# A change to a kernel

A Trainium2 kernel in Tile for eight cores. Each change is traced through the code before it is run; then its result is given, and at the end why.

## The inputs

From the reference program:

~~~python
kernel_name = 'mk_macaron_d1_jaxref_r8_f661d2'
_drawn_inputs = setup_float32
def setup_float32(seed: int=0):
    np.random.seed(seed)
    _w = jnp.asarray
    def _L0_attn_setup():
        import jax, jax.numpy as jnp
        import numpy as np
        W_SEG = 256
        R = 4
        H = 16
        key = jax.random.key(0)
        k0, k1, k2 = jax.random.split(key, 3)
        B, S, Hid = (2, 1024, 128)
        X = jax.random.normal(k0, (B, S, Hid), dtype=jnp.float32)
        Wq = jax.random.normal(k1, (Hid, Hid), dtype=jnp.float32) * 0.02
        bq = jnp.zeros((Hid,), jnp.float32)
        Wkv = jax.random.normal(k2, (Hid, 2 * Hid), dtype=jnp.float32) * 0.02
        bkv = jnp.zeros((2 * Hid,), jnp.float32)
        return {'X': X, 'Wq': Wq, 'bq': bq, 'Wkv': Wkv, 'bkv': bkv}
    _L0_attn_in = _L0_attn_setup()
    def _L0_ffn_setup():
        import jax, jax.numpy as jnp
        import numpy as np
        B, S, D, H, E = (4, 256, 128, 512, 8)
        key = jax.random.key(0)
        ks = jax.random.split(key, 8)
        s_d = 1.0 / np.sqrt(D)
        s_h = 1.0 / np.sqrt(H)
        return {'x': jax.random.normal(ks[0], (B, S, D), dtype=jnp.float32), 'gate_w': jax.random.uniform(ks[1], (E, D), jnp.float32, -s_d, s_d), 'gate_b': jax.random.uniform(ks[2], (E,), jnp.float32, -s_d, s_d), 'w1': jax.random.uniform(ks[3], (E, H, D), jnp.float32, -s_d, s_d), 'b1': jax.random.uniform(ks[4], (E, H), jnp.float32, -s_d, s_d), 'w2': jax.random.uniform(ks[5], (E, D, H), jnp.float32, -s_h, s_h), 'b2': jax.random.uniform(ks[6], (E, D), jnp.float32, -s_h, s_h)}
    _L0_ffn_in = _L0_ffn_setup()
    _d = {'L0_attn_X': _L0_attn_in['X'], 'L0_attn_Wq': _L0_attn_in['Wq'], 'L0_attn_bq': _L0_attn_in['bq'], 'L0_attn_Wkv': _L0_attn_in['Wkv'], 'L0_attn_bkv': _L0_attn_in['bkv'], 'L0_ffn_gate_w': _L0_ffn_in['gate_w'], 'L0_ffn_gate_b': _L0_ffn_in['gate_b'], 'L0_ffn_w1': _L0_ffn_in['w1'], 'L0_ffn_b1': _L0_ffn_in['b1'], 'L0_ffn_w2': _L0_ffn_in['w2'], 'L0_ffn_b2': _L0_ffn_in['b2']}
    _x0 = _d['L0_attn_X']
    _d['L0_attn_X'] = jax.random.normal(jax.random.fold_in(jax.random.key(0), 1), (32, 256, 128), dtype=_x0.dtype)
    del _x0
    return _d
def setup_float32(seed=0):
    import zlib
    import numpy as np
    out = dict(_drawn_inputs(seed))
    spreads = {'L0_attn_bq': (0.0, 0.8), 'L0_attn_bkv': (0.0, 0.1)}
    factors = {'L0_attn_Wq': 8.0, 'L0_attn_Wkv': 2.919}
    for name, (base, spread) in spreads.items():
        noise = np.random.default_rng([zlib.crc32(name.encode()), seed]).standard_normal(out[name].shape)
        drawn = base * np.exp(spread * noise) if base else spread * noise
        out[name] = jnp.asarray(drawn.astype(out[name].dtype))
    for name, factor in factors.items():
        out[name] = (out[name] * factor).astype(out[name].dtype)
    return out
def setup_inputs():
    return {k: jnp.asarray(v).astype(jnp.bfloat16) for k, v in setup_float32(0).items()}
~~~

## The kernel

This version passes the check below. Parts that the changes do not touch are left out, as marked.

~~~python
import random
import concourse.bass as bass
import concourse.tile as tile
from concourse import mybir
from concourse.libnrt import (
    TRN2_NUM_CORES_PER_NODE,
    PhysicalAddress,
    get_dma_mask_from_physical,
    logical_to_physical_core_id,
)
BF = mybir.dt.bfloat16
F16 = mybir.dt.float16
F32 = mybir.dt.float32
ALU = mybir.AluOpType
ACTF = mybir.ActivationFunctionType
AX = mybir.AxisListType
EPS = 1e-5
BIG = 1024.0
PE, ACT, DVE, POOL = "PE", "ACT", "DVE", "POOL"
HOP = 0.19
SAME = {PE: 0.0, ACT: 0.13, DVE: 0.13, POOL: 0.13}
CAPS = {"h": 4, "y": 2}
BIAS = 6.0
TRIES = 100
BANKS = 7
WINDOW, PHASE, COLUMNS, RATE = 3.4133, 8.85, 3350, 1950
SLOW, FIRST = 1.625, 0.8125
FILL, FILL_SLACK, FILL_TO = 128, 0.1, 4200
def input_shard_spec():
    return {"L0_attn_X": (("core_a", "core_b", "hbm"), None, None)}
# ... lines 31 to 34 left out
    def __init__(self, name, shape, dt, cls=""):
        self.name, self.shape, self.dt, self.cls = name, shape, dt, cls
        self.t = self.bank = None
        self.ops = 0
class Planner:
    def __init__(self):
        self.ops, self.writer, self.readers, self.bias = [], {}, {}, 0.0
        self.arrive = {}
        self.goals = []
    def ext(self, key, t):
        self.arrive[key] = t
    def op(self, costs, fn, r=(), w=(), cols=0, lat=0.0):
        o = Op()
        o.lat = lat
        o.cols = cols
        o.fill = 0
        o.costs, o.fn, o.bias, o.users, o.ready = costs, fn, self.bias, [], 0.0
        o.idx = len(self.ops)
        deps = set()
        o.vs = []
        for k in list(r) + list(w):
            v = k[0] if isinstance(k, tuple) else k
            if isinstance(v, V) and v not in o.vs:
                o.vs.append(v)
                v.ops += 1
        for k in r:
            if k in self.arrive:
                o.ready = max(o.ready, self.arrive[k])
            if k in self.writer:
                deps.add(self.writer[k])
        for k in w:
            if k in self.writer:
                deps.add(self.writer[k])
            deps.update(self.readers.get(k, ()))
        for k in r:
            self.readers.setdefault(k, []).append(o)
        for k in w:
            self.writer[k] = o
            self.readers[k] = []
        deps.discard(o)
        o.deps = deps
        for d in deps:
            d.users.append(o)
        self.ops.append(o)
# ... lines 79 to 93 left out
        def clock(t):
            k = int((t + PHASE) / WINDOW)
            if not k or cols[k - 1] < COLUMNS:
                return SLOW
            return 1.0 if k > 1 and cols[k - 2] >= COLUMNS else FIRST
# ... lines 99 to 174 left out
    def emit(self, ps, order, fill=None):
        for o in order:
            for _ in range(o.fill if fill else 0):
                fill()
            for v in o.vs:
                if v.t is None:
                    v.t = ps.tile(v.shape, v.dt, name=v.name, tag=f"bank{v.bank}")
            o.fn(o.eng)
class K:
    def __init__(self, tc, ins, outs):
        self.tc, self.nc, self.ins, self.out = tc, tc.nc, ins, outs[0]
        nc = self.nc
        self.E = {PE: nc.tensor, ACT: nc.scalar, DVE: nc.vector, POOL: nc.gpsimd}
        self.p = Planner()
    def copy_op(self, eng, dst, src):
        if eng == ACT:
            self.nc.scalar.copy(dst, src)
        else:
            self.on(eng, self.E[eng].tensor_copy(dst, src))
    def on(self, eng, ins):
        if eng == POOL:
            self.late = ins
    def loads(self, cp):
        nc, ins, p = self.nc, self.ins, self.p
        t = lambda shape, dt, name: cp.tile(shape, dt, name=name)
# ... lines 200 to 216 left out
        def load_w1(i):
            nc.sync.dma_start_transpose(
                out=self.w1t[:, i * 2048:(i + 1) * 2048].rearrange("p (o r) -> p o r", o=1),
                in_=w1[i * 2048:(i + 1) * 2048, :])
# ... lines 221 to 244 left out
    def consts(self, cp):
        nc, p = self.nc, self.p
        t = lambda shape, dt, name: cp.tile(shape, dt, name=name)
        imp = dict(allow_small_or_imprecise_dtypes=True)
        op = p.op
        p.bias = 100.0
# ... lines 251 to 253 left out
        self.ident = t([128, 128], BF, "ident")
        op({POOL: 0.25}, sel(self.ident[:], [[-1, 128]], ALU.is_equal, 0, 1), r=["ones"], w=["ident"])
        self.identf = t([128, 128], F32, "identf")
        op({POOL: 0.24}, lambda e: nc.gpsimd.tensor_copy(self.identf[:], self.ident[:]), r=["ident"], w=["identf"])
        self.eps = t([128, 1], F32, "eps")
        op({DVE: 0.02}, lambda e: nc.vector.memset(self.eps[:], EPS), w=["eps"])
        gs = t([8, 1], F32, "gs")
        op({DVE: 0.2}, lambda e: nc.vector.tensor_reduce(gs[:], self.gw[:], AX.X, ALU.add), r=["gw"], w=["gs"])
        op({DVE: 0.07}, lambda e: nc.vector.tensor_scalar(gs[:], gs[:], 1.0 / 128, None, ALU.mult), r=["gs"],
           w=["gs"])
        gcn = t([8, 128], F32, "gcn")
        op({DVE: 0.2}, lambda e: nc.vector.tensor_scalar(gcn[:], self.gw[:], gs[:], None, ALU.subtract),
           r=["gs", "gw"], w=["gcn"])
        pc = V("pc", [128, 8], F32)
# ... lines 268 to 272 left out
        op({DVE: 0.08}, lambda e: nc.vector.tensor_tensor(out=self.gwl[:], in0=pc.t[:], in1=self.gwh[:],
                                                          op=ALU.subtract), r=[pc, "gwh"], w=["gwl"])
        self.gb = t([128, 8], F32, "gbf")
        op({DVE: 0.07}, lambda e: nc.vector.tensor_copy(self.gb[:], self.gb16[:]), r=["gb16"], w=["gb"])
        self.xh = [t([128, 4, 128], BF, f"xh{b}") for b in range(2)]
        for b in range(2):
            op({DVE: 0.02}, lambda e, b=b: nc.vector.memset(self.xh[b][:, :, 127:128], 1.0), w=[f"xh1{b}"])
            op({DVE: 0.05}, lambda e, b=b: nc.vector.memset(self.x1[b][:, 512:544], 0.0), w=[f"x1pad{b}"])
        p.bias = 40.0
        self.U = t([128, 128], BF, "U")
        op({POOL: 0.25}, sel(self.U[:], [[1, 128]], ALU.is_gt, 0, -1), r=["ones"], w=["U"])
        op({POOL: 0.12}, lambda e: nc.gpsimd.iota(self.brow[0:1, 1408:1440].rearrange("p (t e) -> p t e", t=4),
                                                  [[0, 4], [64, 8]], base=0, channel_multiplier=0, **imp),
           r=["brow0"], w=["base"])
        self.iota = t([128, 512], F16, "iota")
        op({POOL: 0.5}, lambda e: nc.gpsimd.iota(self.iota[:], [[1, 512]], base=int(-BIG), channel_multiplier=0,
                                                 **imp), w=["iota"])
        r127 = t([128, 128], BF, "r127")
        op({POOL: 0.25}, sel(r127[:], [[0, 128]], ALU.is_equal, -127, 1), r=["ones"], w=["r127"])
        self.cm = t([128, 128], BF, "cm")
        op({DVE: 0.14}, lambda e: nc.vector.tensor_tensor(out=self.cm[:], in0=self.ident[:], in1=r127[:],
                                                          op=ALU.subtract), r=["ident", "r127"], w=["cm"])
        self.slotid = t([128, 8], F32, "slotid")
        for u in range(2):
            op({POOL: 0.1}, lambda e, u=u: nc.gpsimd.iota(self.slotid[64 * u:64 * u + 64, :], [[64, 8]],
                                                          base=int(-BIG), channel_multiplier=1, **imp),
               w=[("slotid", u)])
        self.ident16 = t([128, 128], F16, "ident16")
        op({DVE: 0.1}, lambda e: nc.vector.tensor_copy(self.ident16[:], self.ident[:]), r=["ident"], w=["ident16"])
        p.bias = BIAS
        for e in range(8):
            v = V("w1c", [128, 512], F32, "h")
# ... lines 305 to 309 left out
    def attn_consts(self, cp):
        nc, p = self.nc, self.p
        op = p.op
        p.bias = 0.0
        t = lambda shape, dt, name: cp.tile(shape, dt, name=name)
        self.wp = t([128, 3, 128], BF, "wp")
# ... lines 316 to 319 left out
        for i, (base, cmp, sg) in enumerate(((0, ALU.is_ge, 1), (8, ALU.is_gt, -1))):
            op({POOL: 0.14}, lambda e, i=i, base=base, cmp=cmp, sg=sg: nc.gpsimd.affine_select(
                out=m16[:].rearrange("p r h -> p h r"),
                in_=(m16[:].rearrange("p r h -> p h r") if i else
                     self.ones[:, 0:16].rearrange("p (h r) -> p h r", h=4)),
                pattern=[[-8 * sg, 4], [-32 * sg, 4]], compare_op=cmp, fill=0.0, base=base, channel_multiplier=sg),
               r=["ones", "m16"] if i else ["ones"], w=["m16b" if i else "m16"])
        op({DVE: 0.1}, lambda e: nc.vector.tensor_reduce(self.hm[:], m16[:].rearrange("p r h -> p h r"), AX.X, ALU.add),
           r=["m16b"], w=["hm"])
        for i in range(3):
            for nm, dst, src in (("wqkv", self.wp, self.wq[:] if i == 0 else self.wkv[:, i * 128 - 128:i * 128]),
                                 ("bqkv", self.bp, self.brow[:, i * 128:(i + 1) * 128])):
                op({POOL: 0.24}, lambda e, i=i, dst=dst, src=src: nc.gpsimd.tensor_copy(
                    dst[:, i, :].rearrange("p (r k d) -> p r k d", **perm),
                    src.rearrange("p (k r d) -> p r k d", **perm)), r=[nm], w=[("wbp", nm, i)])
        pq = V("pq", [128, 2], F32)
        def f(e):
            for i in range(2):
                nc.tensor.matmul(pq.t[:, i:i + 1], lhsT=self.bp[:, i, :], rhs=self.ones[:, 0:1], start=True, stop=True)
        op({PE: 0.1}, f, r=[("wbp", "bqkv", 0), ("wbp", "bqkv", 1), "ones"], w=[pq])
        self.bqk = t([128, 2], F32, "bqk")
        op({DVE: 0.08}, lambda e: nc.vector.tensor_scalar(self.bqk[:, 0:1], pq.t[:, 0:1], float(8 ** -0.5), None,
                                                          ALU.mult), r=[pq], w=["bqk0"])
        op({DVE: 0.08}, lambda e: nc.vector.tensor_copy(self.bqk[:, 1:2], pq.t[:, 1:2]), r=[pq], w=["bqk1"])
        self.bkm = t([128, 4], F32, "bkm")
        op({DVE: 0.08}, lambda e: nc.vector.tensor_scalar(self.bkm[:], self.hm[:], self.bqk[:, 1:2], None, ALU.mult),
           r=["hm", "bqk1"], w=["bkm"])
        df = [t([8, 128], BF, f"df{i}") for i in range(2)]
        for i in range(2):
            op({POOL: 0.25}, lambda e, i=i: nc.gpsimd.affine_select(
                out=df[i][:], in_=self.ones[0:8, :], pattern=[[0, 4], [1, 32]], compare_op=ALU.is_equal, fill=0.0,
                base=-i, channel_multiplier=-1), r=["ones"], w=[f"df{i}"])
        op({DVE: 0.12}, lambda e: nc.vector.tensor_tensor(out=df[0][:], in0=df[0][:], in1=df[1][:], op=ALU.subtract),
           r=["df0", "df1"], w=["df"])
        self.thr = t([128, 1], F32, "thr")
        for i in range(4):
            op({POOL: 0.1}, lambda e, i=i: nc.gpsimd.iota(
                self.thr[32 * i:32 * i + 32, :], [[0, 1]], base=int(-BIG), channel_multiplier=64,
                allow_small_or_imprecise_dtypes=True), w=[("thr", i)])
        op({POOL: 0.0}, lambda e: None, r=[("thr", i) for i in range(4)], w=["thr"])
        pb = V("pb", [128, 128], F32)
        op({PE: 0.1}, lambda e: nc.tensor.matmul(pb.t[:], lhsT=df[0][:], rhs=self.b2n[:], start=True, stop=True),
           r=["df", "b2n"], w=[pb])
        self.b2d = t([128, 128], BF, "b2d")
        op({DVE: 0.2, ACT: 0.16}, lambda g: nc.scalar.mul(self.b2d[:], pb.t[:], 0.5) if g == ACT else
           nc.vector.tensor_scalar(self.b2d[:], pb.t[:], 0.5, None, ALU.mult), r=[pb], w=["b2d0"])
        for i in (1, 3):
            op({DVE: 0.2}, lambda e, i=slice(32 * i, 32 * i + 32): nc.vector.scalar_tensor_tensor(
                out=self.b2d[i, :], in0=pb.t[i, :], scalar=0.5, in1=self.b2d[i, :], op0=ALU.mult, op1=ALU.subtract),
               r=[pb, "b2d0"], w=[("b2d", i)])
        op({DVE: 0.0}, lambda e: None, r=[("b2d", 1), ("b2d", 3)], w=["b2d"])
# ... lines 371 to 373 left out
        op({DVE: 0.2}, lambda e: nc.vector.tensor_reduce(gs[:], self.gw[:], AX.X, ALU.add), r=["gw"], w=["gs2"])
        op({DVE: 0.07}, lambda e: nc.vector.tensor_scalar(gs[:], gs[:], 1.0 / 128, None, ALU.mult), r=["gs2"],
           w=["gs2"])
        op({DVE: 0.2}, lambda e: nc.vector.tensor_scalar(
            gpn[:].rearrange("p (r k d) -> p r k d", **perm), self.gw[:].rearrange("p (k r d) -> p r k d", **perm),
            gs[:], None, ALU.subtract), r=["gs2", "gw"], w=["gpn"])
        self.gwp = t([128, 4, 8], F32, "gwp")
        op({POOL: 0.06}, lambda e: nc.gpsimd.memset(self.gwp[:], 0.0), w=["gwp"])
        pp = V("pp", [128, 8], F32)
        op({PE: 0.1}, lambda e: nc.tensor.transpose(pp.t[:], gpn[:], self.identf[0:8, 0:8]), r=["gpn", "identf"],
# ... lines 384 to 388 left out
        mask4 = t([128, 4], BF, "mask4")
        op({POOL: 0.05}, lambda e: nc.gpsimd.memset(mask4[:], 1.0), w=[("mask4", r) for r in range(4)])
        for r in range(4):
            m4 = mask4[32 * r:32 * r + 32, :]
            op({POOL: 0.14}, lambda e, m4=m4: nc.gpsimd.affine_select(
                out=m4, in_=m4, pattern=[[-1, 4]], compare_op=ALU.is_equal, fill=0.0, base=0, channel_multiplier=1),
               r=[("mask4", r)], w=[("mask4", r)])
        self.sel = t([128, 4, 64], BF, "sel")
        op({POOL: 0.6}, lambda e: nc.gpsimd.tensor_copy(self.sel[:], mask4[:].unsqueeze(2).to_broadcast([128, 4, 64])),
           r=[("mask4", r) for r in range(4)], w=["sel"])
        self.rank8 = t([128, 8], F32, "rank8")
        op({POOL: 0.1}, lambda e: nc.gpsimd.iota(self.rank8[:], [[-1, 8]], base=8, channel_multiplier=0,
                                                 allow_small_or_imprecise_dtypes=True), w=["rank8"])
        self.mneg = [t([128, 4, 32], BF, f"mneg{b}") for b in range(2)]
        self.v = [t([128, 4, 4, 9], BF, f"v{b}") for b in range(2)]
        for b in range(2):
            op({POOL: 0.14}, lambda e, b=b: nc.gpsimd.memset(self.mneg[b][:], 0.0), w=[f"mneg{b}"])
            op({POOL: 0.15}, lambda e, b=b: nc.gpsimd.memset(self.v[b][:], 1.0), w=[f"v{b}"])
    def ln_stats(self, x, xk, b, nm):
        nc, sp, op = self.nc, self.sp, self.p.op
        st = sp.tile([128, 4, 6], F32, name=f"st{nm}{b}")
        mv = sp.tile([128, 4, 2], F32, name=f"mv{nm}{b}")
        lv = sp.tile([128, 4], F32, name=f"lv{nm}{b}")
        rstd = sp.tile([128, 4], F32, name=f"rstd{nm}{b}")
        k = f"{nm}{b}"
        for r in range(4):
            op({DVE: 0.2}, lambda e, r=r: nc.vector.bn_stats(st[:, r, :], x[:, r * 128:(r + 1) * 128]), r=[xk],
               w=[("st" + k, r)])
        for r in range(4):
            op({DVE: 0.075}, lambda e, r=r: nc.vector.bn_aggr(mv[:, r, :], st[:, r, :]), r=[("st" + k, r)],
               w=[("mv" + k, r)])
        mvk = [("mv" + k, r) for r in range(4)]
        op({ACT: 0.2}, lambda e: nc.scalar.activation(lv[:], mv[:, :, 1], ACTF.Ln, bias=self.eps[:]),
           r=mvk + ["eps"], w=["lv" + k])
        op({ACT: 0.1}, lambda e: nc.scalar.activation(rstd[:], lv[:], ACTF.Exp, scale=-0.5), r=["lv" + k],
           w=["rstd" + k])
        return mv, lv, rstd
    def route(self, x, xk, b, nm, gate=None):
        nc, sp, op = self.nc, self.sp, self.p.op
        k = f"{nm}{b}"
        first = gate is None
        lgp = V("lgp", [128, 4, 8], F32)
        if first:
            pt = V("xT", [128, 4, 128], BF)
            xt = sp.tile([128, 4, 128], BF, name=f"xt{k}")
            def f(e):
                for r in range(4):
                    nc.tensor.transpose(pt.t[:, r, :], x[:, r * 128:(r + 1) * 128], self.ident[:])
            op({PE: 0.27}, f, r=[xk, "ident"], w=[pt], cols=512)
            op({ACT: 0.48, DVE: 0.6}, lambda g: self.copy_op(g, xt[:], pt.t[:]), r=[pt], w=["xt" + k])
        mv, lv, rstd = self.ln_stats(x, xk, b, nm)
        sd = sp.tile([128, 4], F32, name=f"sd{k}")
        op({ACT: 0.1}, lambda e: nc.scalar.activation(sd[:], lv[:], ACTF.Exp, scale=0.5), r=["lv" + k], w=["sd" + k])
        if first:
            def f(e):
                for r in range(4):
                    nc.tensor.matmul(lgp.t[:, r, :], lhsT=xt[:, r, :], rhs=self.gwh[:], start=True, stop=False)
                    nc.tensor.matmul(lgp.t[:, r, :], lhsT=xt[:, r, :], rhs=self.gwl[:], start=False, stop=True)
            op({PE: 0.25}, f, r=["xt" + k, "gwh", "gwl"], w=[lgp], cols=64)
        else:
            ct, lg1 = gate
            op({PE: 0.17}, lambda e: nc.tensor.matmul(lgp.t[:].rearrange("p r e -> p (r e)"), lhsT=ct[:],
                                                     rhs=self.gwp[:].rearrange("p r e -> p (r e)"), start=True,
                                                     stop=True),
               r=["ct" + str(b)] + [("gwp", r) for r in range(4)], w=[lgp], cols=128)
        c2 = sp.tile([128, 4, 8], F32, name=f"c2{k}")
        bc = lambda a: a.unsqueeze(2).to_broadcast([128, 4, 8])
        op({DVE: 0.1, POOL: 0.2}, lambda e: self.on(e, self.E[e].tensor_tensor(
            out=c2[:], in0=bc(sd[:]), in1=self.gb[:].unsqueeze(1).to_broadcast([128, 4, 8]), op=ALU.mult)),
           r=["sd" + k, "gb"], w=["c2" + k])
        if not first:
            op({DVE: 0.1}, lambda e: nc.vector.tensor_tensor(out=c2[:], in0=c2[:], in1=lg1[:], op=ALU.add),
               r=["c2" + k, f"lg1{b}"], w=["c2" + k])
        lg = sp.tile([128, 4, 8], F32, name=f"lg{k}")
        op({DVE: 0.1}, lambda e: nc.vector.tensor_tensor(out=lg[:], in0=lgp.t[:], in1=c2[:], op=ALU.add),
           r=[lgp, "c2" + k], w=["lg" + k])
        mx = sp.tile([128, 4], F32, name=f"mx{k}")
        op({DVE: 0.1}, lambda e: nc.vector.tensor_reduce(mx[:], lg[:], AX.X, ALU.max), r=["lg" + k], w=["mx" + k])
        eq = sp.tile([128, 4, 8], BF, name=f"eq{k}")
        op({DVE: 0.1}, lambda e: nc.vector.tensor_tensor(out=eq[:], in0=lg[:], in1=bc(mx[:]), op=ALU.is_equal),
           r=["lg" + k, "mx" + k], w=["eq" + k])
        return eq, mv, rstd
    def norm_op(self, x, xk, b, k, r, mv, rstd):
        xh = self.xh[b]
        self.p.op({POOL: 0.45}, lambda e: self.nc.gpsimd.tensor_scalar(
            xh[:, r, 0:127], x[:, r * 128:r * 128 + 127], mv[:, r, 0:1], rstd[:, r:r + 1], ALU.subtract, ALU.mult),
                  r=[xk, ("mv" + k, r), "rstd" + k, f"xh1{b}"], w=[(f"xh{b}", r)])
    def ffn(self, x, xk, b, nm, out, outk, gate=None):
        nc, sp, op = self.nc, self.sp, self.p.op
        k = f"{nm}{b}"
        eq, mv, rstd = self.route(x, xk, b, nm, gate)
        cum = V("cum", [128, 6, 8], F32)
        def f(e):
            cumf = cum.t[:, 0:4, :].rearrange("p t e -> p (t e)")
            nc.tensor.matmul(cum.t[:, 4:6, :], lhsT=self.ones[:], rhs=eq[:, 0:2, :], start=True, stop=False)
            nc.tensor.matmul(cum.t[:, 4:6, :], lhsT=self.ones[:], rhs=eq[:, 2:4, :], start=False, stop=True)
            nc.tensor.matmul(cumf, lhsT=self.ones[:], rhs=self.brow[:, 1408:1440], start=True, stop=False)
            nc.tensor.matmul(cumf, lhsT=self.U[:], rhs=eq[:].rearrange("p t e -> p (t e)"), start=False, stop=False)
            nc.tensor.matmul(cum.t[:, 2:4, :], lhsT=self.ones[:], rhs=eq[:, 0:2, :], start=False, stop=True)
        op({PE: 0.1}, f, r=["eq" + k, "U", "base", "ones"], w=[cum], cols=112)
        pe = sp.tile([128, 4, 8], F32, name=f"pe{k}")
        op({DVE: 0.1}, lambda e: nc.vector.scalar_tensor_tensor(out=pe[:], in0=eq[:], scalar=-BIG, in1=cum.t[:, 0:4, :],
                                                                op0=ALU.mult, op1=ALU.add),
           r=["eq" + k, cum], w=["pe" + k])
        i = 2 * b + (nm == "g")
        op({DVE: 0.1}, lambda e: nc.vector.tensor_reduce(self.counts[:, i:i + 1],
                                                         cum.t[:, 4:6, :].rearrange("p t e -> p (t e)"), AX.X,
                                                         ALU.max), r=[cum], w=[("counts", i)])
        pos = sp.tile([128, 4], F32, name=f"pos{k}")
        op({DVE: 0.1}, lambda e: nc.vector.tensor_reduce(pos[:], pe[:], AX.X, ALU.min), r=["pe" + k], w=["pos" + k])
        xh = self.xh[b]
        P = sp.tile([128, 4, 512], BF, name=f"P{b}", tag=f"P{b}")
        xs = sp.tile([128, 8, 2, 64], BF, name=f"xs{b}", tag=f"xs{b}")
        for r in range(4):
            self.norm_op(x, xk, b, k, r, mv, rstd)
        for u in range(2):
            g = V("xsp", [128, 512], F32, "h")
            for q in range(2):
                r = 2 * q + u
                op({DVE: 0.265}, lambda e, r=r: nc.vector.tensor_scalar(P[:, r, :], self.iota[:], pos[:, r:r + 1],
                                                                        None, ALU.is_equal),
                   r=["pos" + k, "iota"], w=[(f"P{b}", r)])
                op({PE: 0.27}, lambda e, r=r, q=q, g=g: nc.tensor.matmul(g.t[:], lhsT=xh[:, r, :], rhs=P[:, r, :],
                                                                         start=(q == 0), stop=(q == 1)),
                   r=[(f"xh{b}", r), (f"P{b}", r)], w=[g], cols=512)
            op({ACT: 0.48, DVE: 0.6}, lambda e, u=u, g=g: self.copy_op(
                e, xs[:, :, u, :], g.t[:].rearrange("p (e s) -> p e s", e=8)), r=[g], w=[(f"xs{b}", u)])
        pos16 = sp.tile([128, 4], F16, name=f"pos16{k}")
        op({DVE: 0.07}, lambda e: nc.vector.tensor_copy(pos16[:], pos[:]), r=["pos" + k], w=["pos16" + k])
        prow = V("prow", [128, 2, 128], F32)
        def f(e):
            for q in range(2):
                for u in range(2):
                    r = 2 * q + u
                    nc.tensor.matmul(prow.t[64 * u:64 * u + 64, q, :],
                                     lhsT=pos16[:, r:r + 1].to_broadcast([128, 64]), rhs=self.ident16[:],
                                     start=True, stop=True)
        op({PE: 0.25}, f, r=["pos16" + k, "ident16"], w=[prow], cols=512)
        pr = sp.tile([128, 256], F16, name=f"pr{k}")
        op({ACT: 0.27, DVE: 0.33}, lambda g: self.copy_op(g, pr[:], prow.t[:].rearrange("p r t -> p (r t)")),
           r=[prow], w=["pr" + k])
        PT = sp.tile([128, 8, 256], BF, name=f"PT{b}", tag=f"PT{b}")
        for e in range(8):
            costs = {DVE: 0.2} if i == 3 else {DVE: 0.2, POOL: 0.9}
            op(costs, lambda g, e=e: self.on(g, self.E[g].tensor_scalar(
                PT[:, e, :], pr[:], self.slotid[:, e:e + 1], None, ALU.is_equal)),
               r=["pr" + k, ("slotid", 0), ("slotid", 1)], w=[(f"PT{b}", e)])
        S = sp.tile([128, 256], BF, name=f"S{b}", tag=f"S{b}")
        op(costs, lambda g: self.on(g, self.E[g].tensor_scalar(S[:], pr[:], self.thr[:], None, ALU.is_ge)),
           r=["pr" + k, "thr"], w=[f"S{b}"])
        hT = sp.tile([128, 8, 512], BF, name=f"hT{b}", tag=f"hT{b}")
        y = sp.tile([128, 8, 128], BF, name=f"y{b}", tag=f"y{b}")
        for c in range(4):
            py = V("y", [128, 256], F32, "y")
            for ee in range(2):
                e = c * 2 + ee
                ph = V("h", [128, 512], F32, "h")
                def f(_, e=e, ph=ph):
                    for hc in range(4):
                        nc.tensor.matmul(ph.t[:, hc * 128:(hc + 1) * 128],
                                         lhsT=self.w1p[:, e, hc * 128:(hc + 1) * 128],
                                         rhs=xs[:, e, :, :].rearrange("p u s -> p (u s)"), start=True, stop=True)
                op({PE: 0.27}, f, r=[(f"xs{b}", 0), (f"xs{b}", 1), ("w1p", e), "b1"], w=[ph], cols=512)
                def f(g, e=e, ph=ph):
                    if g == ACT:
                        nc.scalar.activation(hT[:, e, :], ph.t[:], ACTF.Relu)
                    else:
                        nc.vector.tensor_scalar_max(hT[:, e, :], ph.t[:], 0.0)
                op({ACT: 0.48, DVE: 0.6}, f, r=[ph], w=[(f"hT{b}", e)])
                def f(_, e=e, ee=ee, py=py):
                    dst = py.t[:, ee * 128:(ee + 1) * 128]
                    for hc in range(4):
                        nc.tensor.matmul(dst, lhsT=hT[:, e, hc * 128:(hc + 1) * 128],
                                         rhs=self.w2t[:, hc, e * 128:(e + 1) * 128], start=(hc == 0),
                                         stop=(hc == 3))
                op({PE: 0.29}, f, r=[(f"hT{b}", e), f"w2t{c // 2}"], w=[(py, ee)], cols=512)
            def f(g, c=c, py=py):
                dst = y[:, c * 2:c * 2 + 2, :].rearrange("p e d -> p (e d)")
                if g == ACT:
                    nc.scalar.mul(dst, py.t[:], 0.5)
                else:
                    nc.vector.tensor_scalar(dst, py.t[:], 0.5, None, ALU.mult)
            op({ACT: 0.27, DVE: 0.33}, f, r=[(py, 0), (py, 1)], w=[(f"y{b}", c)])
        for q in range(2):
            rets = [V(f"ret{u}", [128, 128], F32) for u in range(2)]
            cols = [slice(128 * (2 * q + u), 128 * (2 * q + u) + 128) for u in range(2)]
            def f(_, q=q, rets=rets, cols=cols):
                qs = slice(q * 128, (q + 1) * 128)
                for u in range(2):
                    us = slice(64 * u, 64 * u + 64)
                    nc.tensor.matmul(rets[u].t[:], lhsT=S[us, qs], rhs=self.b2d[us, :], start=True, stop=False)
                for e in range(8):
                    for u in range(2):
                        us = slice(64 * u, 64 * u + 64)
                        nc.tensor.matmul(rets[u].t[:], lhsT=PT[us, e, qs], rhs=y[us, e, :], start=False,
                                         stop=(e == 7))
            op({PE: 0.7}, f, r=[(f"PT{b}", e) for e in range(8)] + [(f"y{b}", i) for i in range(4)] +
               [f"S{b}", "b2d"], w=rets, cols=1152)
            for u in range(2):
                r = 2 * q + u
                op({DVE: 0.2}, lambda e, r=r, v=rets[u], c=cols[u]: nc.vector.tensor_tensor(
                    out=out(r), in0=v.t[:], in1=x[:, c], op=ALU.add), r=[rets[u], xk], w=[(outk, r)])
    def dense(self, x, xk, b, nm, out, outk, gate=None):
        nc, sp, op = self.nc, self.sp, self.p.op
        k = f"{nm}{b}"
        eq, mv, rstd = self.route(x, xk, b, nm, gate)
        bc = lambda a: a.unsqueeze(2).to_broadcast([128, 4, 8])
        rk = sp.tile([128, 4, 8], F32, name=f"rk{k}")
        top = sp.tile([128, 4], F32, name=f"top{k}")
        one = sp.tile([128, 4, 8], F32, name=f"one{k}")
        op({DVE: 0.1}, lambda e: nc.vector.tensor_tensor(
            out=rk[:], in0=eq[:], in1=self.rank8[:].unsqueeze(1).to_broadcast([128, 4, 8]), op=ALU.mult),
           r=["eq" + k, "rank8"], w=["rk" + k])
        op({DVE: 0.1}, lambda e: nc.vector.tensor_reduce(top[:], rk[:], AX.X, ALU.max), r=["rk" + k], w=["top" + k])
        op({DVE: 0.1}, lambda e: nc.vector.tensor_tensor(out=one[:], in0=rk[:], in1=bc(top[:]), op=ALU.is_equal),
           r=["rk" + k, "top" + k], w=["one" + k])
        xh = self.xh[b]
        xT = sp.tile([128, 512], BF, name=f"xT{k}")
        pt = V("xhT", [128, 4, 128], BF)
        for r in range(4):
            self.norm_op(x, xk, b, k, r, mv, rstd)
            op({PE: 0.1}, lambda e, r=r: nc.tensor.transpose(pt.t[:, r, :], xh[:, r, :], self.ident[:]),
               r=[(f"xh{b}", r)], w=[(pt, r)])
        op({ACT: 0.48}, lambda e: nc.scalar.copy(xT[:], pt.t[:].rearrange("p r t -> p (r t)")),
           r=[(pt, r) for r in range(4)], w=["xhT" + k])
        acc = sp.tile([128, 4, 128], F32, name=f"acc{k}")
        op({DVE: 0.5}, lambda e: nc.vector.memset(acc[:], 0.0), w=[("acc" + k, r) for r in range(4)])
        hT = [sp.tile([128, 4, 512], BF, name=f"hd{k}{i}", tag=f"hd{b}{i}") for i in range(2)]
        for e in range(8):
            for hc in range(4):
                ph = V("hd", [128, 512], F32, "h")
                op({PE: 0.3}, lambda _, e=e, hc=hc, ph=ph: nc.tensor.matmul(
                    ph.t[:], lhsT=self.w1p[:, e, hc * 128:(hc + 1) * 128], rhs=xT[:], start=True, stop=True),
                   r=["xhT" + k], w=[ph])
                op({ACT: 0.48}, lambda _, e=e, hc=hc, ph=ph: nc.scalar.activation(hT[e % 2][:, hc, :], ph.t[:],
                                                                                  ACTF.Relu),
                   r=[ph], w=[(f"hd{b}", e % 2, hc)])
            for r in range(4):
                py = V("yd", [128, 128], F32, "y")
                def f(_, e=e, r=r, py=py):
                    for hc in range(4):
                        nc.tensor.matmul(py.t[:], lhsT=hT[e % 2][:, hc, r * 128:(r + 1) * 128],
                                         rhs=self.w2t[:, hc, e * 128:(e + 1) * 128], start=(hc == 0), stop=False)
                    nc.tensor.matmul(py.t[:], lhsT=self.ones[:], rhs=self.brow[:, 384 + e * 128:384 + (e + 1) * 128],
                                     start=False, stop=True)
                op({PE: 0.36}, f, r=[(f"hd{b}", e % 2, hc) for hc in range(4)], w=[py])
                op({DVE: 0.2}, lambda _, e=e, r=r, py=py: nc.vector.scalar_tensor_tensor(
                    out=acc[:, r, :], in0=py.t[:], scalar=one[:, r, e:e + 1], in1=acc[:, r, :], op0=ALU.mult,
                    op1=ALU.add), r=[py, "one" + k, ("acc" + k, r)], w=[("acc" + k, r)])
        for r in range(4):
            s = slice(128 * r, 128 * r + 128)
            op({DVE: 0.2}, lambda e, s=s, r=r: nc.vector.scalar_tensor_tensor(
                out=out(r), in0=acc[:, r, :], scalar=0.5, in1=x[:, s], op0=ALU.mult, op1=ALU.add),
               r=[("acc" + k, r), xk], w=[(outk, r)])
    def attn(self, x1, b):
        nc, sp, op = self.nc, self.sp, self.p.op
        k = f"a{b}"
        xk = f"x1_{b}"
        op({DVE: 0.0}, lambda e: None, r=[(xk, r) for r in range(4)], w=[xk])
        mv, lv, rstd = self.ln_stats(x1[:, 0:512], xk, b, "a")
        pt = V("x1T", [128, 4, 128], F32)
        for r in range(4):
            op({PE: 0.14}, lambda e, r=r: nc.tensor.transpose(pt.t[:, r, :], x1[:, r * 128:(r + 1) * 128],
                                                              self.identf[:]), r=[(xk, r), "identf"], w=[(pt, r)], cols=256)
        xf = sp.tile([128, 4, 128], F32, name=f"xf{b}")
        op({ACT: 0.48, DVE: 0.6}, lambda g: self.copy_op(g, xf[:], pt.t[:]), r=[(pt, r) for r in range(4)],
           w=["xf" + k])
        lp1 = V("lp1", [128, 4, 8], F32)
        hi = sp.tile([128, 4, 128], BF, name=f"hi{b}")
        lo = sp.tile([128, 4, 128], BF, name=f"lo{b}")
        op({POOL: 0.55}, lambda e: self.on(e, nc.gpsimd.tensor_copy(hi[:], xf[:])), r=["xf" + k], w=["hi" + k])
        op({POOL: 1.15}, lambda e: self.on(e, nc.gpsimd.tensor_tensor(out=lo[:], in0=xf[:], in1=hi[:],
                                                                      op=ALU.subtract)),
           r=["xf" + k, "hi" + k], w=["lo" + k])
        def f(e):
            for r in range(4):
                for i, (w, xt) in enumerate(((self.gwh, hi), (self.gwl, hi), (self.gwh, lo))):
                    nc.tensor.matmul(lp1.t[:, r, :], lhsT=xt[:, r, :], rhs=w[:], start=(i == 0), stop=(i == 2))
        op({PE: 0.35}, f, r=["hi" + k, "lo" + k, "gwh", "gwl"], w=[lp1], cols=96)
        lg1 = sp.tile([128, 4, 8], F32, name=f"lg1{b}")
        op({DVE: 0.1, ACT: 0.1}, lambda g: self.copy_op(g, lg1[:], lp1.t[:]), r=[lp1], w=[f"lg1{b}"])
        xh = sp.tile([128, 4, 128], BF, name=f"xha{b}")
        ptx = [V("xTa", [128, 2, 128], BF) for _ in range(2)]
        for r in range(4):
            op({DVE: 0.255}, lambda e, r=r: nc.vector.tensor_scalar(
                xh[:, r, :], x1[:, r * 128:(r + 1) * 128], mv[:, r, 0:1], rstd[:, r:r + 1], ALU.subtract, ALU.mult),
               r=[xk, ("mv" + k, r), "rstd" + k], w=[("xh" + k, r)])
            op({PE: 0.07}, lambda e, r=r: nc.tensor.transpose(ptx[r // 2].t[:, r % 2, :], xh[:, r, :], self.ident[:]),
               r=[("xh" + k, r), "ident"], w=[(ptx[r // 2], r % 2)], cols=128)
        xT = sp.tile([128, 4, 128], BF, name=f"xTa{b}")
        for i in range(2):
            op({ACT: 0.27, DVE: 0.33}, lambda g, i=i: self.copy_op(g, xT[:, 2 * i:2 * i + 2, :],
                                                                   ptx[i].t[:]),
               r=[(ptx[i], 0), (ptx[i], 1)], w=[("xT" + k, i)])
        W = lambda w, i, r: w[:, i, r * 32:(r + 1) * 32]
        qk = [V("q", [128, 128], F32), V("k", [128, 128], F32), V("v", [128, 128], F32)]
        xTk = [("xT" + k, i) for i in range(2)]
        for i in (1, 0):
            def f(e, i=i):
                for r in range(4):
                    nc.tensor.matmul(qk[i].t[32 * r:32 * r + 32, :], lhsT=W(self.wp, i, r), rhs=xT[:, r, :],
                                     start=True, stop=True)
            op({PE: 0.08}, f, r=xTk + [("wbp", "wqkv", i)], w=[qk[i]], cols=128, lat=0.08)
        def f(e):
            for r in range(4):
                dst = qk[2].t[:, r * 32:r * 32 + 32]
                nc.tensor.matmul(dst, lhsT=xT[:, r, :], rhs=W(self.wp, 2, r), start=True, stop=False)
                nc.tensor.matmul(dst, lhsT=self.ones[:], rhs=W(self.bp, 2, r), start=False, stop=True)
        op({PE: 0.22}, f, r=xTk + ["ones", ("wbp", "wqkv", 2), ("wbp", "bqkv", 2)], w=[qk[2]], cols=256)
        v = self.v[b]
        qt = sp.tile([128, 128], BF, name=f"qt{b}")
        kbd = sp.tile([128, 4, 128], BF, name=f"kbd{b}")
        scale = float(8 ** -0.5)
        def f(g):
            if g == ACT:
                for h in range(4):
                    nc.scalar.activation(kbd[:, h, :], qk[1].t[:], ACTF.Identity, scale=self.hm[:, h:h + 1],
                                         bias=self.bkm[:, h:h + 1])
            else:
                nc.vector.scalar_tensor_tensor(
                    out=kbd[:], in0=qk[1].t[:].unsqueeze(1).to_broadcast([128, 4, 128]), scalar=self.bqk[:, 1:2],
                    in1=self.hm[:].unsqueeze(2).to_broadcast([128, 4, 128]), op0=ALU.add, op1=ALU.mult)
        op({ACT: 1.38, DVE: 0.6}, f, r=[qk[1], "hm", "bkm", "bqk1"], w=["kbd" + k])
        op({ACT: 0.25, DVE: 0.2}, lambda g: nc.scalar.activation(
            qt[:], qk[0].t[:], ACTF.Identity, scale=scale, bias=self.bqk[:, 0:1]) if g == ACT else
           nc.vector.tensor_scalar(qt[:], qk[0].t[:], scale, self.bqk[:, 0:1], ALU.mult, ALU.add),
           r=[qk[0], "bqk0"], w=["qt" + k])
        op({ACT: 0.16, DVE: 0.2}, lambda g: self.copy_op(
# ... lines 717 to 719 left out
        G = lambda a, r, g: a[32 * r:32 * r + 32, :, 64 * g:64 * g + 64]
        for r in range(4):
            s = V(f"s{r}", [128, 256], F32, f"s{b}")
            def f(e, r=r, s=s):
                for g in range(2):
                    nc.tensor.matmul(s.t[64 * g:64 * g + 64, :],
                                     lhsT=qt[32 * r:32 * r + 32, 64 * g:64 * g + 64], rhs=G(kbd, r, g),
                                     start=True, stop=True)
# ... lines 728 to 734 left out
        mts = sp.tile([128, 128], BF, name=f"mts{b}")
        op({ACT: 0.16, DVE: 0.2}, lambda g: self.copy_op(g, mts[:], mt.t[:]), r=[mt], w=["mts" + k])
        es = sp.tile([128, 4, 256], BF, name=f"es{b}")
        for r in range(4):
            s = V(f"sT{r}", [128, 256], F32, f"s{b}")
            def f(e, r=r, s=s):
                rs = slice(32 * r, 32 * r + 32)
                for h in range(4):
                    for g in range(2):
                        gs = slice(64 * g, 64 * g + 64)
                        dst = s.t[gs, 64 * h:64 * h + 64]
                        nc.tensor.matmul(dst, lhsT=kbd[rs, h, gs], rhs=qt[rs, gs], start=True, stop=False)
                        nc.tensor.matmul(dst, lhsT=self.sel[rs, h, :], rhs=mts[rs, gs], start=False, stop=True)
            op({PE: 0.14}, f, r=["kbd" + k, "qt" + k, "mts" + k, "sel"], w=[s], cols=256, lat=0.12)
            op({ACT: 0.265}, lambda e, r=r, s=s: nc.scalar.activation(es[:, r, :], s.t[:], ACTF.Exp), r=[s],
               w=[("es" + k, r)])
        cn = sp.tile([128, 4, 4, 8], F32, name=f"cn{b}")
        rec = sp.tile([128, 4, 4], F32, name=f"rec{b}")
        cs = V("ctx", [128, 4, 4, 9], F32)
        for r in range(4):
            def f(e, r=r):
                for h in range(4):
                    for g in range(2):
                        gs = slice(64 * g, 64 * g + 64)
                        nc.tensor.matmul(cs.t[gs, r, h, :], lhsT=es[gs, r, h * 64:(h + 1) * 64],
                                         rhs=v[gs, r, h, :], start=True, stop=True)
# ... lines 761 to 763 left out
        op({DVE: 0.2}, lambda e: nc.vector.tensor_tensor(
            out=cn[:], in0=cs.t[:, :, :, 0:8], in1=rec[:].unsqueeze(3).to_broadcast([128, 4, 4, 8]), op=ALU.mult),
           r=csk + ["rec" + k], w=["cn" + k])
        diag = x1[:, 0:544].rearrange("p (r c) -> p r c", c=136)[:, :, 0:128].rearrange(
            "p r (k c) -> p r k c", c=32)[:, :, :, 0:8]
        cnk = ["cn" + k]
        op({DVE: 0.2}, lambda e: nc.vector.tensor_tensor(out=diag, in0=diag, in1=cn[:], op=ALU.add),
           r=cnk + [xk, f"x1pad{b}"], w=[xk])
        pct = V("pct", [128, 128], F32)
        op({PE: 0.2}, lambda e: nc.tensor.transpose(pct.t[:], cn[:].rearrange("p r k d -> p (r k d)"),
                                                    self.identf[:]), r=cnk + ["identf"], w=[pct], cols=256)
        ct = sp.tile([128, 128], F32, name=f"ct{b}")
        op({ACT: 0.17, DVE: 0.2}, lambda g: self.copy_op(g, ct[:], pct.t[:]), r=[pct], w=["ct" + str(b)])
        return ct, lg1
    def layers(self, moe):
        for b in range(2):
            self.p.bias = BIAS if b == 0 else 0.0
            moe(self.x[b][:], f"x{b}", b, "f", lambda r, b=b: self.x1[b][:, r * 128:(r + 1) * 128], f"x1_{b}")
            gate = self.attn(self.x1[b], b)
            moe(self.x1[b][:, 0:512], f"x1_{b}", b, "g", self.res[b], f"res{b}", gate)
    def run(self):
        tc, nc = self.tc, self.nc
        with tc.sbuf_pool(name="c", bufs=1) as cp, tc.sbuf_pool(name="s", bufs=1) as sp, \
                tc.psum_pool(name="ps", bufs=1) as ps:
            self.sp = sp
            self.x1 = [cp.tile([128, 544], F32, name=f"x1_{b}") for b in range(2)]
            self.sent = [cp.tile([128, n], BF, name=f"res{i}") for i, n in enumerate((256,) * 4)]
            self.flag = cp.tile([128, 2], BF, name="flag")
            part = lambda i, r: self.sent[i][:, r * 128:(r + 1) * 128]
            self.res = [lambda r, b=b: part(2 * b + r // 2, r % 2) for b in range(2)]
            self.counts = cp.tile([128, 4], F32, name="counts")
            ET = mybir.EngineType
            self.every = [cp.tile([128, 8, 256], BF, name=f"every{i}") for i in range(4)]
            self.flags = cp.tile([128, 8, 2], BF, name="flags")
            with tc.manual_schedule(engines={ET.PE, ET.Activation, ET.DVE, ET.Pool}):
# ... lines 799 to 808 left out
                spare = ps.tile([128, FILL], F32, name="spare", tag="spare")
# ... lines 810 to 813 left out
    def deliver(self, cp, sp, ps):
        tc, nc = self.tc, self.nc
        tc.hold_ready_signals([list(range(8))], self.late.ins)
        with tc.manual_schedule(engines={mybir.EngineType.SP, mybir.EngineType.DVE}):
            self.send_to_first()
            most = cp.tile([1, 1], mybir.dt.int32, name="most")
# ... lines 820 to 828 left out
    def dst(self, i):
        of = self.out[:, :, :].rearrange("b s d -> (b s d)").rearrange("(c b p f) -> b p c f", c=8, b=2, p=128)
        return of[i // 2][:, :, i % 2 * 256:i % 2 * 256 + 256]
    def send_to_first(self):
        tc = self.tc
# ... lines 834 to 854 left out
    def send_to_all(self):
        tc = self.tc
        with tc.collective(replica_groups=[list(range(8))], shared_outs=[e[:] for e in self.every], sems=4) as cc:
            for every, sent, sem in zip(self.every, self.sent, cc.sems):
                inc = cc.remote_dma_broadcast_einops(every[:], sent[:], remote_sem=sem, repeat="R p f -> S p R f")
                cc.wait_inc(sem, inc, acquire=[every[:]])
        for i, every in enumerate(self.every):
            self.nc.sync.dma_start(out=self.dst(i), in_=every[:])
def kernel(tc, ins, outs):
    K(tc, ins, outs).run()
~~~

## The check

Each version is built for the chip and then run in the instruction-level simulator with its race detector on. The run must end, and the outputs must be finite and agree with the reference within bounds. A version can fail by a data race, a semaphore race, a deadlock, NaN or inf, wrong values, a read of memory that it has not written, or a refusal by the build. The simulator fills memory that was never written with NaN and refuses most reads of bytes that still belong to an earlier tile. Tile gives a tile its slot at its first write; tiles of one tag take their slots in the order in which the code first writes them, while other ready work may be reordered; a deadlock over slots is found when the kernel is built.

## Change 1, to the kernel above

~~~diff
--- before.py
+++ after.py
@@ -422,7 +422,11 @@
            r=mvk + ["eps"], w=["lv" + k])
         op({ACT: 0.1}, lambda e: nc.scalar.activation(rstd[:], lv[:], ACTF.Exp, scale=-0.5), r=["lv" + k],
            w=["rstd" + k])
-        return mv, lv, rstd
+        nmr = sp.tile([128, 4], F32, name=f"nmr{nm}{b}")
+        op({POOL: 0.15, DVE: 0.08}, lambda e: self.on(e, self.E[e].scalar_tensor_tensor(
+            out=nmr[:], in0=mv[:, :, 0], scalar=-1.0, in1=rstd[:], op0=ALU.mult, op1=ALU.mult)),
+           r=mvk + ["rstd" + k], w=["nmr" + k])
+        return mv, lv, rstd, nmr
     def route(self, x, xk, b, nm, gate=None):
         nc, sp, op = self.nc, self.sp, self.p.op
         k = f"{nm}{b}"
@@ -436,7 +440,7 @@
                     nc.tensor.transpose(pt.t[:, r, :], x[:, r * 128:(r + 1) * 128], self.ident[:])
             op({PE: 0.27}, f, r=[xk, "ident"], w=[pt], cols=512)
             op({ACT: 0.48, DVE: 0.6}, lambda g: self.copy_op(g, xt[:], pt.t[:]), r=[pt], w=["xt" + k])
-        mv, lv, rstd = self.ln_stats(x, xk, b, nm)
+        mv, lv, rstd, nmr = self.ln_stats(x, xk, b, nm)
         sd = sp.tile([128, 4], F32, name=f"sd{k}")
         op({ACT: 0.1}, lambda e: nc.scalar.activation(sd[:], lv[:], ACTF.Exp, scale=0.5), r=["lv" + k], w=["sd" + k])
         if first:
@@ -467,16 +471,20 @@
         eq = sp.tile([128, 4, 8], BF, name=f"eq{k}")
         op({DVE: 0.1}, lambda e: nc.vector.tensor_tensor(out=eq[:], in0=lg[:], in1=bc(mx[:]), op=ALU.is_equal),
            r=["lg" + k, "mx" + k], w=["eq" + k])
-        return eq, mv, rstd
-    def norm_op(self, x, xk, b, k, r, mv, rstd):
-        xh = self.xh[b]
-        self.p.op({POOL: 0.45}, lambda e: self.nc.gpsimd.tensor_scalar(
-            xh[:, r, 0:127], x[:, r * 128:r * 128 + 127], mv[:, r, 0:1], rstd[:, r:r + 1], ALU.subtract, ALU.mult),
-                  r=[xk, ("mv" + k, r), "rstd" + k, f"xh1{b}"], w=[(f"xh{b}", r)])
+        return eq, mv, rstd, nmr
+    def norm(self, eng, out, x, mv, rstd, nmr):
+        if eng == ACT:
+            self.nc.scalar.activation(out, x, ACTF.Identity, scale=rstd, bias=nmr)
+        else:
+            self.on(eng, self.E[eng].tensor_scalar(out, x, mv, rstd, ALU.subtract, ALU.mult))
+    def norm_op(self, x, xk, b, k, r, mv, rstd, nmr):
+        self.p.op({DVE: 0.255, POOL: 0.76, ACT: 0.345}, lambda e: self.norm(
+            e, self.xh[b][:, r, 0:127], x[:, r * 128:r * 128 + 127], mv[:, r, 0:1], rstd[:, r:r + 1],
+            nmr[:, r:r + 1]), r=[xk, ("mv" + k, r), "rstd" + k, "nmr" + k, f"xh1{b}"], w=[(f"xh{b}", r)])
     def ffn(self, x, xk, b, nm, out, outk, gate=None):
         nc, sp, op = self.nc, self.sp, self.p.op
         k = f"{nm}{b}"
-        eq, mv, rstd = self.route(x, xk, b, nm, gate)
+        eq, mv, rstd, nmr = self.route(x, xk, b, nm, gate)
         cum = V("cum", [128, 6, 8], F32)
         def f(e):
             cumf = cum.t[:, 0:4, :].rearrange("p t e -> p (t e)")
@@ -500,13 +508,13 @@
         P = sp.tile([128, 4, 512], BF, name=f"P{b}", tag=f"P{b}")
         xs = sp.tile([128, 8, 2, 64], BF, name=f"xs{b}", tag=f"xs{b}")
         for r in range(4):
-            self.norm_op(x, xk, b, k, r, mv, rstd)
+            self.norm_op(x, xk, b, k, r, mv, rstd, nmr)
         for u in range(2):
             g = V("xsp", [128, 512], F32, "h")
             for q in range(2):
                 r = 2 * q + u
-                op({DVE: 0.265}, lambda e, r=r: nc.vector.tensor_scalar(P[:, r, :], self.iota[:], pos[:, r:r + 1],
-                                                                        None, ALU.is_equal),
+                op({DVE: 0.265, POOL: 1.76}, lambda e, r=r: self.on(e, self.E[e].tensor_scalar(
+                    P[:, r, :], self.iota[:], pos[:, r:r + 1], None, ALU.is_equal)),
                    r=["pos" + k, "iota"], w=[(f"P{b}", r)])
                 op({PE: 0.27}, lambda e, r=r, q=q, g=g: nc.tensor.matmul(g.t[:], lhsT=xh[:, r, :], rhs=P[:, r, :],
                                                                          start=(q == 0), stop=(q == 1)),
@@ -591,7 +599,7 @@
     def dense(self, x, xk, b, nm, out, outk, gate=None):
         nc, sp, op = self.nc, self.sp, self.p.op
         k = f"{nm}{b}"
-        eq, mv, rstd = self.route(x, xk, b, nm, gate)
+        eq, mv, rstd, nmr = self.route(x, xk, b, nm, gate)
         bc = lambda a: a.unsqueeze(2).to_broadcast([128, 4, 8])
         rk = sp.tile([128, 4, 8], F32, name=f"rk{k}")
         top = sp.tile([128, 4], F32, name=f"top{k}")
@@ -606,7 +614,7 @@
         xT = sp.tile([128, 512], BF, name=f"xT{k}")
         pt = V("xhT", [128, 4, 128], BF)
         for r in range(4):
-            self.norm_op(x, xk, b, k, r, mv, rstd)
+            self.norm_op(x, xk, b, k, r, mv, rstd, nmr)
             op({PE: 0.1}, lambda e, r=r: nc.tensor.transpose(pt.t[:, r, :], xh[:, r, :], self.ident[:]),
                r=[(f"xh{b}", r)], w=[(pt, r)])
         op({ACT: 0.48}, lambda e: nc.scalar.copy(xT[:], pt.t[:].rearrange("p r t -> p (r t)")),
@@ -645,7 +653,7 @@
         k = f"a{b}"
         xk = f"x1_{b}"
         op({DVE: 0.0}, lambda e: None, r=[(xk, r) for r in range(4)], w=[xk])
-        mv, lv, rstd = self.ln_stats(x1[:, 0:512], xk, b, "a")
+        mv, lv, rstd, nmr = self.ln_stats(x1[:, 0:512], xk, b, "a")
         pt = V("x1T", [128, 4, 128], F32)
         for r in range(4):
             op({PE: 0.14}, lambda e, r=r: nc.tensor.transpose(pt.t[:, r, :], x1[:, r * 128:(r + 1) * 128],
@@ -670,9 +678,9 @@
         xh = sp.tile([128, 4, 128], BF, name=f"xha{b}")
         ptx = [V("xTa", [128, 2, 128], BF) for _ in range(2)]
         for r in range(4):
-            op({DVE: 0.255}, lambda e, r=r: nc.vector.tensor_scalar(
-                xh[:, r, :], x1[:, r * 128:(r + 1) * 128], mv[:, r, 0:1], rstd[:, r:r + 1], ALU.subtract, ALU.mult),
-               r=[xk, ("mv" + k, r), "rstd" + k], w=[("xh" + k, r)])
+            op({DVE: 0.255, POOL: 0.76, ACT: 0.345}, lambda e, r=r: self.norm(
+                e, xh[:, r, :], x1[:, r * 128:(r + 1) * 128], mv[:, r, 0:1], rstd[:, r:r + 1], nmr[:, r:r + 1]),
+               r=[xk, ("mv" + k, r), "rstd" + k, "nmr" + k], w=[("xh" + k, r)])
             op({PE: 0.07}, lambda e, r=r: nc.tensor.transpose(ptx[r // 2].t[:, r % 2, :], xh[:, r, :], self.ident[:]),
                r=[("xh" + k, r), "ident"], w=[(ptx[r // 2], r % 2)], cols=128)
         xT = sp.tile([128, 4, 128], BF, name=f"xTa{b}")
~~~

### Trace

1. Hunks in the diff's order.
 - `ln_stats`: new SBUF tile `nmr{nm}{b}`, [128,4] F32, written by one `scalar_tensor_tensor` on Pool or DVE under key `"nmr" + k`; the function now returns four values.
 - `route`, first hunk: unpacks four values.
 - `route` return and `norm_op`: returns four; a new helper `norm` picks ACT `activation` or `tensor_scalar`; `norm_op` may run on DVE, Pool or ACT and reads `"nmr" + k`.
 - `ffn`: unpacks four, passes `nmr`; the `P` build may also run on Pool.
 - `dense`: unpacks four, passes `nmr`.
 - `attn`: unpacks four; the `xh` normalisation may run on DVE, Pool or ACT.
 No PSUM tile, bank class, `tag=` argument or explicit semaphore is added.

2. Arity. `ln_stats` has two printed callers: `mv, lv, rstd, nmr = self.ln_stats(x, xk, b, nm)` in `route` and the one with `x1[:, 0:512]` in `attn`. `route` has two: `ffn` and `dense`, both with `eq, mv, rstd, nmr =`. `norm_op` is called in the same two places with eight arguments against `(self, x, xk, b, k, r, mv, rstd, nmr)`. The counts agree.

3. Value of `nmr`. `in0=mv[:, :, 0], scalar=-1.0, in1=rstd[:]`, both ops mult, gives (mean·-1)·rstd. `mv` is [128,4,2], so `mv[:, :, 0]` is [128,4] with step 2; `rstd` and `nmr` are [128,4]. ACT then forms Identity(x·rstd + (-mean·rstd)), which equals (x - mean)·rstd of the other two engines. The Trainium skill's ScalarE page gives exactly `func(scale * in + bias)` in fp32 internally. For r=0 the bias is column 0, for r=3 column 3, matching `rstd[:, r:r + 1]` and `mv[:, r, 0:1]`. The difference from the old form is fp32 rounding ahead of a BF output.

4. Is `nmr` written before it is read? The writer registers `w=["nmr" + k]` with `k = f"{nm}{b}"`. First trip: nm="f", b=0, key `nmrf0`; `norm_op` gets `ffn`'s `k`, also `f0`. Middle trip: `attn` b=0 has `k = "a0"` and reads `nmra0`, written with nm="a". Last: `g1` for both. The writer reads `mvk` (four aggregates) and `rstd` under its key. `deps.add(self.writer[k])` places each read after its write in the plan, and Tile supplies the semaphores. Closed for all six uses.

5. Tile names. The f-string gives `nmrf0`, `nmra0`, `nmrg0` and three for b=1, so within one pass no two calls share a slot. Whether `dense` is traced a second time with the same nm is in left-out lines; its sibling tiles `mv`, `lv` and `rstd` follow the same naming and the same `sp` pool, so `nmr` follows their fate. Growth is 16 bytes per partition each, before padding.

6. Does moving `norm_op` off Pool lose an order that the Pool queue supplied? `xh[b]` is shared by the passes f and g. The reader of `(xh{b}, r)` in pass f is the `xsp` matmul, with `r=[(f"xh{b}", r), (f"P{b}", r)]`. Pass g's `norm_op` writes the same key, so `deps.update(self.readers.get(k, ()))` orders it behind that matmul whatever the engine. The ones column 127 has its own key `xh1{b}`, still read, and the write covers columns 0:127 only. For `x1`, `attn` writes the diagonal with `w=[xk]`; its readers list now holds the ACT, DVE or Pool normalisation of `attn`, which reads `xk`. The diagonal add therefore waits for it on every choice of engine.

7. `P` on Pool. It reads `self.iota` (F16, SBUF) and `pos[:, r:r + 1]` (F32, SBUF) and writes BF SBUF; no PSUM operand. The `PT` ops already run this form, F16 input with an F32 pointer scalar and `is_equal` into BF, on either engine. `P{b}` is reused by pass g; key `(P{b}, r)` has the matmul as reader, so the rewrite waits. Integers in iota are -1024 to -513, exact in F16. Closed.

8. Pool after Pool. The skill's GPSIMD page warns that consecutive Pool instructions do not synchronise the Q7 cores when one reads partitions another core wrote. `nmr`, `xh` and `P` all read and write the same partition lane 0..127 that they consume, so each core reads only its own 16 partitions.

9. DVE hazards. The new `scalar_tensor_tensor` has two SBUF inputs, both starting at partition 0, so it is not an instruction with inputs in different quadrants. The read after write `rstd`→`nmr`→norm is a tracked tile dependence in Tile, which emits the waits.

10. ACT operands. Scale `rstd[:, r:r+1]` and bias `nmr[:, r:r+1]` are [128,1] F32 in SBUF. The `kbd` code uses the same shape of call: `ACTF.Identity, scale=self.hm[:, h:h + 1], bias=self.bkm[:, h:h + 1]`. The skill says cheap functions such as identity are in every table set, and loads are placed by the compiler. Input is BF in pass f (`self.x[b]`) and F32 for `x1`; both are admissible.

11. Is `scalar_tensor_tensor` legal on Pool? The printed code had it only on `nc.vector`. Operands are SBUF, F32, with no PSUM operand, so the stated GPSIMD ban on PSUM is not met. The Trainium skill does not say that Pool lacks this instruction, nor that it has it. The planner may pick Pool (0.15) or DVE (0.08). This stays open as a refusal risk, with nothing printed that turns it into a failure.

12. `self.late`. Before, `norm_op` on Pool did not set it; now `self.on` sets it for any Pool-run norm, `nmr` or `P`. `tc.hold_ready_signals([list(range(8))], self.late.ins)` uses the last one emitted. `emit` calls `o.fn(o.eng)` in plan order, so a later Pool instruction moves the hold later or leaves it. Could it now be an instruction depending on a remote arrival? All of these depend only on local x, stats and positions, so the ready signal waits for work that does not need a peer. No cycle appears. The old `lo`, `c2`, `PT` ops still set `late`, so it exists. For i == 3, `PT` and `S` stay on DVE, as before.

13. Schedule and banks. Costs change which order the planner draws; the planner and bank lines are partly left out. No V is added, `h` still has its cap of 4, and the new ops hold no bank. The op that returns the chosen engine passes `e` to `norm`, `self.E[e]` and `on` consistently; `xh` in the `P` matmul is still bound by `xh = self.xh[b]`.

14. Weighing. Values, keys, write-after-read order and the hold all close. The riskiest new access is the `nmr` read as ACT bias, closed by `w=["nmr" + k]` against `"nmr" + k` in both readers; the remaining doubt is the Pool form of `scalar_tensor_tensor`, a possible build refusal. The forecast is a pass.

Verdict before the run: it passes the check (chance of passing: 77 in 100).

### Result

The version was refused by the build.

~~~text
ValueError: I-413: Engine Pool is invalid for TensorScalarPtr instruction. Must be DVE. A scalar_tensor_tensor runs only on the Vector engine (DVE), and the compiler refuses the program. Use nc.vector.scalar_tensor_tensor
~~~

## Trying a fix

Step 11 left open this very refusal risk. The message's `scalar_tensor_tensor`, its Pool engine and its TensorScalarPtr instruction are the `nmr` op in `ln_stats` with cost `POOL: 0.15`; it is the only such call printed with a Pool choice. A repair can keep it on DVE.

~~~diff
--- before.py
+++ after.py
@@ -424,6 +424,6 @@
            w=["rstd" + k])
         nmr = sp.tile([128, 4], F32, name=f"nmr{nm}{b}")
-        op({POOL: 0.15, DVE: 0.08}, lambda e: self.on(e, self.E[e].scalar_tensor_tensor(
-            out=nmr[:], in0=mv[:, :, 0], scalar=-1.0, in1=rstd[:], op0=ALU.mult, op1=ALU.mult)),
+        op({DVE: 0.08}, lambda e: nc.vector.scalar_tensor_tensor(
+            out=nmr[:], in0=mv[:, :, 0], scalar=-1.0, in1=rstd[:], op0=ALU.mult, op1=ALU.mult),
            r=mvk + ["rstd" + k], w=["nmr" + k])
         return mv, lv, rstd, nmr
~~~

With DVE as its only cost key, the `nmr` op can no longer reach Pool, and its operands, value and keys are unchanged. The Pool forms left for the norm and `P` are `tensor_scalar`, which `norm_op` and `PT` already used there. The planner draws a new order, likely with the same bank limits, and the first refusal may have hidden a later fault. No tile is added, so a pass is expected. Chance of passing: 88 in 100.

The patched version passed the check.

The patch cures the fault: the build accepts the version and the check passes, though it was not run on a chip. The `nmr` op gives up its Pool choice. The norms and the `P` build keep their new engine choices. Which engines the planner chose for them is not shown, so the run does not prove each placement. No other printed `scalar_tensor_tensor` needs mending.

## Why change 1 failed

A `scalar_tensor_tensor` runs only on the Vector engine. The rule comes from the build's message. Before the change, every printed call of it stood on `nc.vector` with DVE as the engine, or under the DVE branch of `kbd`, so the planner could not move one to Pool. The refusal shows that the planner picked Pool for at least one `nmr` op.

On a chip. The build refuses this version, so no program exists and nothing reaches a chip.

The trace in hindsight. Step 11 went wrong. It asked the right question, "Is `scalar_tensor_tensor` legal on Pool?", and then let the absence of a rule stand as a mild risk: "nothing printed that turns it into a failure". Step 14 forecast a pass on that basis.

The printed code gave a hint, though no proof. The printed ops with a Pool alternative before the change (`c2`, `PT`, `S`) call `tensor_tensor` or `tensor_scalar` through `self.E`. Each `scalar_tensor_tensor` in it (`pe`, `b2d`, `kbd`, the two in `dense`) is fixed to `nc.vector`. All but the last one in `dense` read PSUM; that one has only SBUF tensors and still names DVE alone. The new op was the first printed one to offer this instruction to Pool.

Steps 8 and 12 counted `nmr` among the Pool ops before its legality was known. In the patched version it never runs there, so the pass says nothing of those parts. The value of `nmr` in step 3, its keys in step 4 and the order in step 6 agree with the pass.

To carry over. When a change lets the planner place an instruction on a second engine, check that exact instruction on each engine offered. `scalar_tensor_tensor` is DVE only, even with all operands in SBUF, while the `tensor_tensor` of `lo` and, before the change, the `tensor_scalar` of `norm_op` build on Pool.
